# A change to a kernel

A Trainium2 kernel in raw Bass. Each change is traced through the code before it is run; then its result is given, and at the end why.

## The inputs

From the reference program:

~~~python
kernel_name = 'mk_early_fusion_d2_tok_img1024_r4_016a52'
~~~

The reference program's inputs, by name, type and shape:

~~~text
x: float32 [32, 3, 96, 96]
txt: float32 [32, 32, 256]
L0_tok_w: float32 [256, 768]
L0_tok_b: float32 [256]
L0_tok_cls_token: float32 [256]
L0_tok_pos: float32 [37, 256]
L0_attn_WQ: float32 [256, 256]
L0_attn_bQ: float32 [256]
L0_attn_WK: float32 [256, 256]
L0_attn_bK: float32 [256]
L0_attn_WV: float32 [256, 256]
L0_attn_bV: float32 [256]
L0_attn_WO: float32 [16, 256]
L0_attn_bO: float32 [256]
L0_ffn_Wr: float32 [256, 8]
L0_ffn_br: float32 [8]
L0_ffn_W1: float32 [8, 256, 512]
L0_ffn_b1: float32 [8, 512]
L0_ffn_W2: float32 [8, 512, 256]
L0_ffn_b2: float32 [8, 256]
L1_attn_c_attn_w: float32 [256, 768]
L1_attn_c_attn_b: float32 [768]
L1_attn_c_proj_w: float32 [256, 256]
L1_attn_c_proj_b: float32 [256]
L1_ffn_w1: float32 [1024, 256]
L1_ffn_conv_w: float32 [1024, 1, 3]
L1_ffn_conv_b: float32 [1024]
L1_ffn_w2: float32 [256, 1024]
~~~

## The kernel

This version passes the check below. Parts that the changes do not touch are left out, as marked.

~~~python
from contextlib import ExitStack
import numpy as np
import concourse.bass as bass
from concourse import mybir
F32 = mybir.dt.float32
BF16 = mybir.dt.bfloat16
I32 = mybir.dt.int32
ALU = mybir.AluOpType
ACT = mybir.ActivationFunctionType
X = mybir.AxisListType.X
B, T, D = 32, 69, 256
IMG = 37
PAIRS = B // 2
# ... lines 14 to 31 left out
HF = 1024
HFC = HF // 128
# ... lines 34 to 37 left out
BANKS0 = dict(
    a=[("turn_o", 2), ("embed", 0), ("turn_x2", 2), ("logits", 2), ("turn_x", 0), ("rank", 2), ("k", 0)],
    b=[("project", 2), ("turn_e", 0), ("v", 0)],
    c=[("q", 0)],
    d=[("attend0", 1)],
    e=[("scores0", 1), ("scores2", 1)],
    f=[("scores1", 1), ("scores3", 1)],
    g=[("turn_p0", 1), ("turn_p1", 1), ("turn_p2", 1), ("turn_p3", 1)],
)
BANKS0["h"] = BANKS0["g"]
# ... lines 48 to 58 stand in the diff
def reads(s, order, stage, done=False, n=PAIRS):
    at = [name for name, _ in order].index(stage) + (1 if done else 0)
    if not isinstance(s, int):
        return s * len(order) + sum((1 if k < at else 0) - lag for k, (_, lag) in enumerate(order))
    return sum(min(max(s - lag + (1 if k < at else 0), 0), n) for k, (_, lag) in enumerate(order))
def in_tiles(p, k):
    return not isinstance(p, int) or 2 * p + k < TILES
def wait(eng, sem, value):
    if not isinstance(value, int) or value > 0:
        eng.wait_ge(sem, value)
# ... lines 69 to 72 left out
        body(s)
    for s in range(n - 1, n + lags):
        body(s)
# ... lines 76 to 85 stand in the diff
    ctx = ExitStack()
    with ctx:
        def sb(name, shape, dt=F32):
            return ctx.enter_context(nc.sbuf_tensor(name, shape, dt))
# ... lines 90 to 95 stand in the diff
        results = nc.dram_tensor("expert_results", (TILES * 128, D), F32, kind="Internal").ap()
        cf = sb("consts_f32", [128, CF.width])
        cb = sb("consts_bf16", [128, CB.width], BF16)
        ident = cf[:, CF.at("ident")]
# ... lines 100 to 119 left out
        f2 = sb("f2", [128, HFC, D], BF16)
        conv = sb("conv", [128, HFC, 4])
# ... lines 122 to 146 left out
        x2 = sb("x2", [T, 2, D])
        x2t = sb("x2t", [128, KC, 2, TP])
# ... lines 149 to 183 left out
        NW = HFC * 2 * TP
        cut = lambda i: ffn[:, i * NW:(i + 1) * NW].rearrange("p (j b t) -> p j b t", j=HFC, b=2)
        hs, yc, z = cut(0), cut(1), cut(2)
        zb = ffn[:, 3 * NW:3 * NW + NW // 2].bitcast(BF16).rearrange("p (j b t) -> p j b t", j=HFC, b=2)
        f_raw = [sb("f_raw1", [128, KC * HF]), sb("f_raw2", [128, HFC * D])]
        f_abs = sb("f_abs", [128, 2])
        f_mean = sb("f_mean", [128, 2])
# ... lines 191 to 195 left out
        am = sb("am", [T, 2, 2])
        qs = sb("qs", [T, 4, 2])
        diag = sb("diag", [T, 2, 2, T])
        s1b = sb("s1b", [128, 2, T])
        zmax = sb("zmax", [128, 2, T])
        spare = sb("spare", [1, 384], BF16)
        spare_at = {}
        def carry_wait(eng):
            first = 0 if eng is nc.gpsimd else 192
            at = spare_at[first] = (spare_at.get(first, 0) + 1) % 192
            return eng.tensor_tensor(spare[:, first + at:first + at + 1], ones[0:1, 0:1], ones[0:1, 0:1], ALU.mult)
# ... lines 207 to 222 left out
        slots_made = sem("slots_made")
        rows_listed = sem("rows_listed")
        NAMES = ("h_made x_made x_turned q_made k_made v_made scores_made p_turned attended o_turned projected "
                 "x2_made x2_turned var1_made rstd1_made var2_made rstd2_made qbd_made v_ready q_ready "
                 "max_made diff_made prob_made o_made rden_made ln_chain").split()
        LS = [{n: sem(f"{n}_{l}") for n in NAMES} for l in range(2)]
        BS = [{k: sem(f"bank_{k}_read_{l}") for k in "abcdefghi"} for l in range(2)]
        counted = sem("counted")
        table_chain = sem("table_chain")
        tables_made = sem("tables_made")
        gates_made = sem("gates_made")
        logits_exp = sem("logits_exp")
        ffn_w_in = sem("ffn_w_in")
# ... lines 236 to 258 left out
        FN = ("quant_chain quantized diag1_made x2_turned_b spread1_made hidden_made conv_mid conv_prev conv_next tanh_made "
              "z_made zmax_made max_turned diag2_chain spread2_made z_rounded z_int ffn_made out_ready out_stored").split()
        F = {n: sem(f"ffn_{n}") for n in FN}
# ... lines 262 to 265 left out
        def _(sp):
# ... lines 267 to 271 left out
            sp.dma_start(tok_bias[0:1, :], a["cls"].unsqueeze(0)).then_inc(embed_w_in, 16)
# ... lines 273 to 283 left out
            sp.dma_start(wo0[DH:DH + 1, :], a["bo0"].unsqueeze(0)).then_inc(attn0_w_in, 16)
# ... lines 285 to 299 left out
            def store_tokens(p):
                sp.wait_ge(LS[0]["x2_made"], 2 * p + 2)
                sp.dma_start(rows[bass.ds(2 * T * p, 2 * T), :].rearrange("(b t) d -> t b d", b=2),
                             x2[:]).then_inc(rows_stored, 16)
# ... lines 304 to 321 left out
        def _(pool):
# ... lines 323 to 329 left out
            def spread_queries(S, BK, p, at, units):
                for u in units:
# ... lines 332 to 334 left out
                    q = qt[:, m, b, :].rearrange("p (g q) -> p g q", g=NG).unsqueeze(2)
                    pool.tensor_tensor(
                        qbd[u % 2][:], q.broadcast_to([128, NG, HPB, QG]),
                        head_mask.unsqueeze(1).unsqueeze(3).broadcast_to([128, NG, HPB, QG]), ALU.mult,
                    ).then_inc(S["qbd_made"], 1)
            def inverse_deviation(S, which, made, done, p):
                wait(pool, S[made], p + 1)
                pool.tensor_tensor(veps[:, which, :], mv[:, which, :, 1], cf[0:T, CF.at("eps")], ALU.add).then_inc(S[done], 1)
                pool.wait_ge(S[done], 2 * p + 1)
                pool.tensor_tensor(rstd[:, which, :], veps[:, which, :],
                                   cf[0:T, CF.at("minus_half")], ALU.pow).then_inc(S[done], 1)
            def body(s):
                if live(s, 1, PAIRS):
                    spread_queries(S, BS[0], s - 1, reads(s - 1, BANKS0["c"], "q", done=True), (2, 3))
# ... lines 349 to 400 left out
            def body1(s):
# ... lines 402 to 407 left out
                if live(s, 0, PAIRS):
                    wait(pool, S["x_made"], 2 * s + 2)
                    hp = h[:, bass.ds(2 * s, 2), :]
                    pool.tensor_tensor(hp, hp, o_bias1[:].unsqueeze(1).broadcast_to([T, 2, D]), ALU.add).then_inc(bias_added, 1)
# ... lines 412 to 419 left out
        def _(act):
# ... lines 421 to 423 left out
            def softmax_exp(S, p, u):
                act.wait_ge(S["diff_made"], UNITS * p + u + 1)
                wait(act, S["p_turned"], UNITS * p + u - 1)
                act.activation(prob[u % 2][:], diff[u % 2][:], ACT.Exp, scale=DH ** -0.5).then_inc(S["prob_made"], 1)
            def move_pt(S, BK, p, u):
                act.wait_ge(S["p_turned"], UNITS * p + u + 1)
                wait(act, S["attended"], UNITS * p + u - 1)
                act.activation(
                    pt[u % 2][:, :, 0:4, :].rearrange("t h g q -> t g h q"),
                    banks["g"][0:T, 0:4 * SR].rearrange("t (g h q) -> t g h q", g=4, h=HPB), ACT.Copy,
                ).then_inc(BK["g"], 1)
                act.activation(pt[u % 2][:, :, 4, :], banks["h"][0:T, 0:SR].rearrange("t (h q) -> t h q", h=HPB),
                               ACT.Copy).then_inc(BK["h"], 1)
            def move_ot(S, BK, p, L):
                act.wait_ge(S["o_turned"], p + 1)
                wait(act, S["projected"], p)
                if L == 0:
                    act.activation(ot[0:DH + 1, 0, :, 0:T],
                                   banks["a"][0:DH + 1, 0:2 * T].rearrange("p (b t) -> p b t", b=2),
                                   ACT.Copy).then_inc(BK["a"], 1)
                else:
                    act.activation(ot[:, :, :, 0:T],
                                   banks["a"][:, 0:4 * T].rearrange("p (c b t) -> p c b t", c=KC, b=2),
                                   ACT.Copy).then_inc(BK["a"], 1)
            def move_xt(S, BK, p):
                act.wait_ge(S["x_turned"], p + 1)
                wait(act, S["v_made"], p)
                act.activation(xt[:, :, :, 0:T],
                               banks["a"][:, 0:4 * T].rearrange("p (c b t) -> p c b t", c=KC, b=2),
                               ACT.Copy).then_inc(BK["a"], 1)
# ... lines 454 to 469 left out
            def body(s):
                if live(s, 2, PAIRS):
                    move_ot(S, BK, s - 2, 0)
                if live(s, 1, PAIRS):
                    softmax_exp(S, s - 1, 0)
                    softmax_exp(S, s - 1, 1)
                if live(s, 0, PAIRS):
                    act.wait_ge(embedded, s + 1)
                    wait(act, rows_turned, s)
                    act.activation(et[:].rearrange("p c b t -> p (c b t)"), banks["a"][:, 0:KC * 2 * IMG],
                                   ACT.Copy).then_inc(BK["a"], 1)
                if live(s, 1, PAIRS):
                    move_pt(S, BK, s - 1, 0)
                    softmax_exp(S, s - 1, 2)
                    move_pt(S, BK, s - 1, 1)
                    softmax_exp(S, s - 1, 3)
                    move_pt(S, BK, s - 1, 2)
                if live(s, 2, PAIRS):
# ... lines 488 to 490 left out
                    act.activation(x2t[:, :, :, 0:T],
                                   banks["a"][:, 0:4 * T].rearrange("p (c b t) -> p c b t", c=KC, b=2),
                                   ACT.Copy).then_inc(BK["a"], 1)
# ... lines 494 to 506 left out
            def move_x(t, k):
                wait(act, tile_turned, t + 1)
                wait(act, hid_made, t - 1)
                act.activation(xgt[k], banks["a"][:, 0:D], ACT.Copy).then_inc(tile_moved, 1)
# ... lines 511 to 542 left out
            S, BK, order = LS[1], BS[1], BANKS1
            def middle_tap(p, g):
                j0, j1 = GROUPS[g]
                act.wait_ge(BK["c"], reads(p + 2, order["c"], f"hidden{g}", done=True))
                wait(act, F["z_made"], p)
# ... lines 548 to 555 stand in the diff
                wait(act, F["ffn_made"], p)
                act.activation(zb[:, :, :, 0:T], z[:, :, :, 0:T], ACT.Identity,
                               bias=cf[:, CF.at("rounding")][:, 1:2]).then_inc(F["z_int"], 1)
            def body1(s):
                if live(s, 2, PAIRS):
# ... lines 561 to 573 stand in the diff
                if live(s, 0, PAIRS):
                    move_xt(S, BK, s)
                if live(s, 1, PAIRS):
                    softmax_exp(S, s - 1, 3)
# ... lines 578 to 589 stand in the diff
                if live(s, 1, PAIRS):
                    move_pt(S, BK, s - 1, 3)
                if live(s, 2, PAIRS):
# ... lines 593 to 603 stand in the diff
        def _(dve):
            S, BK, order = LS[0], BS[0], BANKS0
            dve.wait_ge(consts_in, 48)
# ... lines 607 to 613 left out
            def norms_before(s, which, order=(("x2", 2), ("x", 0))):
                return reads(s, order, ("x", "x2")[which], done=True)
            def softmax_shift(S, BK, p, u):
# ... lines 617 to 619 left out
                dve.tensor_reduce(rowmax[:, u % 2, :], sc, X, ALU.max).then_inc(S["max_made"], 1)
                wait(dve, S["prob_made"], UNITS * p + u - 1)
                dve.wait_ge(S["max_made"], UNITS * p + u + 1)
                dve.tensor_tensor(diff[u % 2][:], sc, rowmax[:, u % 2, :].unsqueeze(2).broadcast_to([SR, NG, T]),
# ... lines 624 to 634 left out
            def normed(S, which, dst, src, p):
                dve.wait_ge(S[("rstd1_made", "rstd2_made")[which]], 2 * p + 2)
                for b in range(2):
                    dve.tensor_scalar(dst[:, b, :], src(p, b), mv[:, which, b, 0:1], rstd[:, which, b:b + 1],
                                      ALU.subtract, ALU.mult).then_inc(S[("x_made", "x2_made")[which]], 1)
            def attend_out(S, BK, p, b, L):
                dve.wait_ge(S["attended"], UNITS * p + 2 * b + 2)
                o = heads_out[b][:, 0:H * (DH + 1)].rearrange("t (h d) -> t h d", h=H)
                dve.reciprocal(rden[:, b, :], o[:, :, DH]).then_inc(S["rden_made"], 1)
                wait(dve, S["o_turned"], p)
                dve.wait_ge(S["rden_made"], 2 * p + b + 1)
                dve.tensor_tensor(on[:, b, :].rearrange("t (h d) -> t h d", h=H), o[:, :, 0:DH],
                                  rden[:, b, :].unsqueeze(2).broadcast_to([T, H, DH]), ALU.mult).then_inc(BK["di"[b]], 1)
                if L == 0:
                    dve.wait_ge(BK["di"[b]], p + 1)
                    dve.tensor_reduce(zs[:, b, 0:DH], on[:, b, :].rearrange("t (h d) -> t d h", h=H),
                                      X, ALU.add).then_inc(S["o_made"], 1)
            def move_v(S, BK, p, L):
                dve.wait_ge(S["v_made"], p + 1)
                wait(dve, S["attended"], UNITS * p)
                dve.tensor_tensor(
                    vv[:, :, :, 0:DH], banks["b"][0:T, :].rearrange("t (b h d) -> t b h d", b=2, h=H),
                    v_bias[:, L, :].rearrange("t (h d) -> t h d", h=H).unsqueeze(1).broadcast_to([T, 2, H, DH]),
                    ALU.add).then_inc(BK["b"], 1)
            def body(s):
# ... lines 660 to 662 left out
                if live(s, 2, PAIRS):
# ... lines 664 to 668 left out
                    dve.wait_ge(BK["b"], reads(s, order["b"], "project", done=True))
# ... lines 670 to 672 left out
                if live(s, 2, PAIRS):
                    wait(dve, rows_stored, 16 * (s - 2))
                    normed(S, 1, x2, row_of, s - 2)
                if live(s, 0, PAIRS):
                    p = s
                    dve.wait_ge(rows_turned, p + 1)
                    dve.tensor_tensor(h[0:IMG, bass.ds(2 * p, 2), :],
                                      banks["b"][0:IMG, :].rearrange("t (b d) -> t b d", b=2),
                                      base.unsqueeze(1).broadcast_to([IMG, 2, D]), ALU.add).then_inc(BK["b"], 1)
                    dve.wait_ge(text_in, 16 * p + 16)
                    dve.wait_ge(BK["b"], reads(s, order["b"], "turn_e", done=True))
# ... lines 684 to 691 left out
                if live(s, 2, PAIRS):
                    p = s - 2
                    c = Chain(dve, route_chain, p, 9)
                    dve.wait_ge(logits_made, p + 1)
                    at = banks["a"][0:T, 0:2 * E].rearrange("t (b e) -> t b e", b=2)
                    wide = lambda v: v.unsqueeze(2).broadcast_to([T, 2, E])
                    rows = lambda name: cf[0:T, CF.at(name)].unsqueeze(1).broadcast_to([T, 2, E])
                    dve.tensor_tensor(lg[:], at, br[:].unsqueeze(1).broadcast_to([T, 2, E]), ALU.add).then_inc(BK["a"], 1)
                    dve.wait_ge(BK["a"], reads(s, order["a"], "logits", done=True))
                    c(dve.tensor_reduce(lmax[:], lg[:], X, ALU.max))
                    c(dve.tensor_tensor(lrel[:, bass.ds(2 * p, 2), :], lg[:], wide(lmax[:]), ALU.subtract))
                    c(dve.tensor_tensor(cand[:], lg[:], wide(lmax[:]), ALU.is_equal))
                    c(dve.tensor_tensor(cand[:], cand[:], rows("countdown"), ALU.mult))
                    c(dve.tensor_reduce(cmax[:], cand[:], X, ALU.max))
# ... lines 706 to 710 left out
                if live(s, 2, PAIRS):
                    dve.wait_ge(ranked, p + 1)
                    dve.tensor_tensor(rk[:], at, rows("list_start"), ALU.add).then_inc(BK["a"], 1)
                    dve.wait_ge(BK["a"], reads(s, order["a"], "rank", done=True))
                    c(dve.tensor_tensor(rk[:], rk[:], onehot[:, bass.ds(2 * p, 2), :], ALU.mult))
                    c(dve.tensor_reduce(slot[:, bass.ds(2 * p, 2)], rk[:], X, ALU.add))
# ... lines 717 to 726 left out
            c = Chain(dve, table_chain, 0, 22)
            nt = 2 * TPAIRS
            const = lambda name: cf[:, CF.at(name)]
            over_tiles = lambda v: v.unsqueeze(1).broadcast_to([128, nt, E])
            over_experts = lambda v: v.unsqueeze(2).broadcast_to([128, nt, E])
# ... lines 732 to 734 left out
            c(dve.tensor_tensor(step, count[:].unsqueeze(2).broadcast_to([128, E, 18]),
                                const("tile_bounds").unsqueeze(1).broadcast_to([128, E, 18]), ALU.is_gt))
            c(dve.tensor_reduce(tiles_of[:], step, X, ALU.add))
            c(dve.tensor_tensor_scan(tile_end[:], ones[:, 0:E], tiles_of[:], 0.0, ALU.mult, ALU.add))
            c(dve.tensor_tensor(tile_start[:], tile_end[:], tiles_of[:], ALU.subtract))
            c(dve.scalar_tensor_tensor(shift_e[:], tile_start[:], -128.0, const("list_start"), ALU.mult, ALU.add))
            c(dve.tensor_tensor(tab, over_experts(const("tile_no")), over_tiles(tile_end[:]), ALU.is_ge))
            c(dve.tensor_reduce(cols[:, 0, :], tab, X, ALU.add))
# ... lines 743 to 745 left out
            c(dve.tensor_tensor(tab, tab2, over_tiles(shift_e[:]), ALU.mult))
            c(dve.tensor_reduce(cols[:, 2, :], tab, X, ALU.add))
            c(dve.tensor_scalar(cols[:, 1, :], cols[:, 0, :], float(E), None, ALU.is_lt))
            c(dve.scalar_tensor_tensor(cols[:, 2, :], const("tile_no"), 128.0, cols[:, 2, :], ALU.mult, ALU.add))
            c(dve.scalar_tensor_tensor(cols[:, 2, :], cols[:, 2, :], -float(NO_LIST), cols[:, 1, :], ALU.add, ALU.mult))
            dve.tensor_scalar(start_i[:], cols[:, 2, :], float(NO_LIST), None, ALU.add).then_inc(tables_made, 1)
            dve.wait_ge(ffn_abs_added, 1)
            c(dve.tensor_scalar(f_mean[:], banks["b"][:, 0:2], 1.0 / (D * HF), 1e-5, ALU.mult, ALU.max))
            dve.reciprocal(f_inv[:], f_mean[:]).then_inc(ffn_scales_made, 1)
            c(dve.tensor_tensor(lexp_w[:], onehot[:], shift_e[0:T].unsqueeze(1).broadcast_to([T, B, E]), ALU.mult))
            c(dve.tensor_reduce(yrow[:], lexp_w[:], X, ALU.add))
# ... lines 757 to 759 left out
            c(dve.tensor_reduce(gate[:], lexp[:], X, ALU.add))
            dve.reciprocal(gate[:], gate[:]).then_inc(gates_made, 1)
# ... lines 762 to 786 left out
            steps(dve, TPAIRS, 2, tiles)
            dve.wait_ge(attn1_w_in, 16 * 4)
            dve.wait_ge(ffn_w_chain, 6)
# ... lines 790 to 798 stand in the diff
                    banks["c"][:, 0:(j1 - j0) * 2 * TP].rearrange("p (j b t) -> p j b t", b=2, t=TP)[:, :, :, 0:T],
                    s1b[:].unsqueeze(1).broadcast_to([128, j1 - j0, 2, T]), ALU.mult).then_inc(BK["c"], 1)
            def outer_taps(p, g):
                for j in range(*GROUPS[g]):
                    dve.wait_ge(F["conv_mid"], HFC * p + j + 1)
                    dve.scalar_tensor_tensor(yc[:, j, :, 1:T], hs[:, j, :, 0:T - 1], conv[:, j, 0:1],
                                             yc[:, j, :, 1:T], ALU.mult, ALU.add).then_inc(F["conv_prev"], 1)
                for j in range(*GROUPS[g]):
                    dve.wait_ge(F["conv_prev"], HFC * p + j + 1)
                    dve.scalar_tensor_tensor(yc[:, j, :, 0:T - 1], hs[:, j, :, 1:T], conv[:, j, 2:3],
                                             yc[:, j, :, 0:T - 1], ALU.mult, ALU.add).then_inc(F["conv_next"], 1)
            NORMS = (("x", 0), ("x2", 2))
# ... lines 811 to 816 stand in the diff
                    for b in range(2):
                        dve.scalar_tensor_tensor(row_of(p, b), yg[:, b, :], gate[:, bass.ds(2 * p + b, 1)],
                                                 row_of(p, b), ALU.mult, ALU.add).then_inc(h_mixed, 1)
# ... lines 820 to 823 left out
                if live(s, 3, PAIRS):
                    p = s - 3
                    dve.wait_ge(F["tanh_made"], p + 1)
                    dve.scalar_tensor_tensor(z[:, :, :, 0:T].rearrange("p j b t -> p (j b) t"), z[:, :, :, 0:T].rearrange("p j b t -> p (j b) t"), 1.0,
                                             yc[:, :, :, 0:T].rearrange("p j b t -> p (j b) t"), ALU.add, ALU.mult).then_inc(F["z_made"], 1)
                    dve.wait_ge(F["z_made"], p + 1)
                    wait(dve, F["max_turned"], p)
                    dve.tensor_reduce(zmax[:], z[:, :, :, 0:T].rearrange("p j b t -> p b t j"), X, ALU.max,
                                      apply_absolute_value=True).then_inc(F["zmax_made"], 1)
# ... lines 833 to 835 left out
                if live(s, 2, PAIRS):
# ... lines 837 to 842 left out
                    dve.wait_ge(BK["b"], reads(s, order["b"], "project", done=True))
                    moments(S, 1, row_of, p, norms_before(s, 1, NORMS))
                if live(s, 1, PAIRS):
                    softmax_shift(S, BK, s - 1, 2)
# ... lines 847 to 861 stand in the diff
                    wait(dve, F["spread1_made"], p)
                    dve.tensor_tensor(diag[:, 0], ident[0:T, 0:T].unsqueeze(1).broadcast_to([T, 2, T]),
                                      qs[:, 1, :].unsqueeze(2).broadcast_to([T, 2, T]), ALU.mult).then_inc(F["diag1_made"], 1)
# ... lines 865 to 895 stand in the diff
                    for b in range(2):
                        ins = dve.scalar_tensor_tensor(row_of(p, b), banks["b"][0:T, b * D:(b + 1) * D], qs[:, 3, b:b + 1],
                                                       row_of(p, b), ALU.mult, ALU.add)
                        if b == 0:
                            ins.then_inc(F["diag2_chain"], 1)
                            c3.n += 1
                    ins.then_inc(BK["b"], 1)
                    c3.end()
# ... lines 904 to 917 stand in the diff
            mm = nc.tensor.matmul
            S, BK, order = LS[0], BS[0], BANKS0
            pe.wait_ge(consts_in, 48)
# ... lines 921 to 923 left out
            def bank_free(BK, order, s, bank, stage):
                wait(pe, BK[bank], reads(s, order[bank], stage))
            def bank_moved(BK, order, s, bank, stage):
                pe.wait_ge(BK[bank], reads(s, order[bank], stage, done=True))
            def scores(S, BK, order, s, p, u):
                b, m, bank = u // 2, u % 2, "ef"[u % 2]
                pe.wait_ge(S["qbd_made"], UNITS * p + u + 1)
                if u == 0:
                    bank_moved(BK, order, s - 1, "a", "k")
                wait(pe, S["diff_made"], UNITS * p + u - 1)
                sc = banks[bank][0:SR, :]
                for g in range(NG):
                    mm(sc[:, g * T:(g + 1) * T], qbd[u % 2][:, g, :, :].rearrange("p h q -> p (h q)"),
                       kt[:, m, b, 0:T], start=True, stop=False)
                    ins = mm(sc[:, g * T:(g + 1) * T], cb[0:QG, CB.at("query_of_row")],
                             cb[0:QG, CB.at("mask")][:, g * T:(g + 1) * T], start=False, stop=True)
                ins.then_inc(S["scores_made"], 1)
            def turn_p(S, BK, order, s, p, u):
                pe.wait_ge(S["prob_made"], UNITS * p + u + 1)
                for g in range(NG):
                    bank, at = ("g", g) if g < 4 else ("h", 0)
                    if g in (0, 4):
                        bank_free(BK, order, s, bank, f"turn_p{u}")
                    ins = nc.tensor.transpose(banks[bank][0:T, at * SR:(at + 1) * SR], prob[u % 2][:, g, :],
                                              ident[0:SR, 0:SR])
                ins.then_inc(S["p_turned"], 1)
            def attend(S, BK, order, s, p, u):
                b, half = u // 2, u % 2
                bank_moved(BK, order, s, "g", f"turn_p{u}")
                bank_moved(BK, order, s, "h", f"turn_p{u}")
                if u == 0:
                    bank_moved(BK, order, s - 1, "b", "v")
                if half == 0:
                    bank_free(BK, order, s, "di"[b], f"attend{b}")
                for i in range(HPB):
                    hd = half * HPB + i
                    first = (b * H + hd) * (DH + 1)
                    ins = mm(heads_out[b][:, hd * (DH + 1):(hd + 1 + AHEAD) * (DH + 1)],
                             pt[u % 2][:, i, :, :].rearrange("k g q -> k (g q)")[:, 0:T],
                             values_t[:, first:first + (1 + AHEAD) * (DH + 1)], start=True, stop=True)
                ins.then_inc(S["attended"], 1)
            def turn_rows(dst_bank, src):
                for b in range(2):
                    for c in range(KC):
                        at = (c * 2 + b) * T
                        ins = nc.tensor.transpose(banks[dst_bank][:, at:at + T], src[:, b, c * 128:(c + 1) * 128],
                                                  ident[0:T, 0:T])
                return ins
            def queries_or_keys(S, BK, order, s, kind):
                bank, stage = (("c", "q"), ("a", "k"))[kind]
                bank_free(BK, order, s, bank, stage)
# ... lines 975 to 980 left out
            def values(S, BK, order, s):
                bank_free(BK, order, s, "b", "v")
# ... lines 983 to 987 left out
            def body(s):
                if live(s, 1, PAIRS):
                    scores(S, BK, order, s, s - 1, 0)
                if live(s, 2, PAIRS):
                    p = s - 2
                    bank_free(BK, order, s, "a", "turn_o")
                    pe.wait_ge(S["o_made"], 2 * p + 2)
                    for b in range(2):
                        ins = nc.tensor.transpose(banks["a"][0:DH + 1, b * T:(b + 1) * T], zs[:, b, :], ident[0:T, 0:T])
                    ins.then_inc(S["o_turned"], 1)
                if live(s, 1, PAIRS):
                    scores(S, BK, order, s, s - 1, 1)
                if live(s, 2, PAIRS):
                    bank_moved(BK, order, s, "a", "turn_o")
                    bank_free(BK, order, s, "b", "project")
# ... lines 1003 to 1005 left out
                if live(s, 0, PAIRS):
                    pe.wait_ge(patches_in, 16 * s + 16)
                    bank_free(BK, order, s, "a", "embed")
# ... lines 1009 to 1014 left out
                if live(s, 1, PAIRS):
                    turn_p(S, BK, order, s, s - 1, 0)
                    scores(S, BK, order, s, s - 1, 2)
                if live(s, 0, PAIRS):
                    bank_moved(BK, order, s, "a", "embed")
                    bank_free(BK, order, s, "b", "turn_e")
                    mm(banks["b"][:, 0:1], cb[:, CB.at("ones")], cb[:, CB.at("ones")][:, 0:1], start=True, stop=True)
                    for b in range(2):
                        for c in range(KC):
                            ins = nc.tensor.transpose(banks["b"][0:IMG, b * D + c * 128:b * D + (c + 1) * 128],
                                                      et[:, c, b, :], ident)
                    ins.then_inc(rows_turned, 1)
                if live(s, 1, PAIRS):
                    turn_p(S, BK, order, s, s - 1, 1)
                    attend(S, BK, order, s, s - 1, 0)
                    scores(S, BK, order, s, s - 1, 3)
                if live(s, 1, PAIRS):
                    attend(S, BK, order, s, s - 1, 1)
                    turn_p(S, BK, order, s, s - 1, 2)
                if live(s, 2, PAIRS):
                    pe.wait_ge(S["x2_made"], 2 * (s - 2) + 2)
                    bank_free(BK, order, s, "a", "turn_x2")
                    turn_rows("a", x2).then_inc(S["x2_turned"], 1)
                if live(s, 1, PAIRS):
                    attend(S, BK, order, s, s - 1, 2)
                    turn_p(S, BK, order, s, s - 1, 3)
                if live(s, 2, PAIRS):
                    bank_moved(BK, order, s, "a", "turn_x2")
# ... lines 1043 to 1047 left out
                if live(s, 0, PAIRS):
                    bank_free(BK, order, s, "a", "turn_x")
                    pe.wait_ge(S["x_made"], 2 * s + 2)
                    turn_rows("a", xn).then_inc(S["x_turned"], 1)
                if live(s, 1, PAIRS):
                    attend(S, BK, order, s, s - 1, 3)
                if live(s, 0, PAIRS):
                    bank_moved(BK, order, s, "a", "turn_x")
                    queries_or_keys(S, BK, order, s, 0)
                if live(s, 2, PAIRS):
# ... lines 1058 to 1060 left out
                    bank_free(BK, order, s, "a", "rank")
# ... lines 1062 to 1076 left out
            bank_free(BK, order, PAIRS + LAGS, "b", "project")
# ... lines 1078 to 1083 left out
            def turn_tile(t, k, loads):
                wait(pe, gathered[k], loads)
                wait(pe, tile_moved, t)
                for c in range(KC):
                    ins = nc.tensor.transpose(banks["a"][:, c * 128:(c + 1) * 128], xg[k][:, c * 128:(c + 1) * 128], ident)
# ... lines 1089 to 1097 left out
            def turn_hidden(t, k):
                wait(pe, hid_biased, t + 1)
                wait(pe, hid_moved, t - 1)
                for c in range(HC):
                    ins = nc.tensor.transpose(banks["gh"[k]][:, c * 128:(c + 1) * 128], hpre[k][:, c * 128:(c + 1) * 128], ident)
# ... lines 1103 to 1130 left out
            S, BK, order = LS[1], BS[1], BANKS1
            pe.wait_ge(attn1_w_in, 16 * 4)
            pe.wait_ge(clears_done, 5)
            pe.wait_ge(ffn_w_chain, 6)
            pe.wait_ge(y_biased, TILES)
# ... lines 1136 to 1141 stand in the diff
                    for c in range(KC):
                        ins = mm(banks["c"][:, (j - j0) * 2 * TP:(j - j0 + 1) * 2 * TP], f1[:, c, j * 128:(j + 1) * 128],
                                 x2tb[:, c, :, :].rearrange("p b t -> p (b t)"), start=c == 0, stop=c == KC - 1)
                ins.then_inc(F["hidden_made"], 1)
            def body1(s):
                if live(s, 1, PAIRS):
                    scores(S, BK, order, s, s - 1, 0)
                if live(s, 2, PAIRS):
# ... lines 1150 to 1160 stand in the diff
                    for b in range(2):
                        for c in range(KC):
                            ins = mm(banks["b"][0:T, b * D:(b + 1) * D], ot[:, c, b, 0:T], wo1[:, c, :],
# ... lines 1164 to 1198 stand in the diff
                    bank_free(BK, order, s, "a", "turn_x2")
                    at = banks["a"][:].bitcast(BF16)
                    for b in range(2):
                        for c in range(KC):
                            o = (c * 2 + b) * TP
                            ins = nc.tensor.transpose(at[:, o:o + T], xq[:, b, c * 128:(c + 1) * 128],
# ... lines 1205 to 1222 stand in the diff
                    bank_free(BK, order, s, "b", "ffn_out")
                    for b in range(2):
                        for j in range(HFC):
                            ins = mm(banks["b"][0:T, b * D:(b + 1) * D], zb[:, j, b, 0:T], f2[:, j, :],
# ... lines 1227 to 1235 stand in the diff
class Columns:
    def __init__(self, **parts):
        self.parts = {k: np.asarray(v, np.float32) for k, v in parts.items()}
# ... lines 1239 to 1249 left out
def rows_of(v, n=128):
    return np.broadcast_to(np.asarray(v, np.float32)[None, :], (n, len(v)))
_p = np.arange(128)
CF = Columns(
    ident=np.eye(128),
# ... lines 1255 to 1265 left out
CB = Columns(
# ... lines 1267 to 1269 left out
    before=np.arange(T)[:, None] < np.arange(T)[None, :],
    ones=np.ones((128, 128)),
    ident=np.eye(128),
)
def laid_out(x):
# ... lines 1275 to 1282 left out
    return {
# ... lines 1284 to 1308 left out
        "conv": np.ascontiguousarray(np.concatenate(
            [f(x["L1_ffn_conv_w"])[:, 0, :], f(x["L1_ffn_conv_b"])[:, None]], 1).reshape(HFC, 128, 4).transpose(1, 0, 2)),
# ... lines 1311 to 1322 left out
~~~

## The check

Each version is built for the chip and then run in the instruction-level simulator with its race detector on. The run must end, and the outputs must be finite and agree with the reference within bounds. A version can fail by a data race, a semaphore race, a deadlock, NaN or inf, wrong values, a read of memory that it has not written, or a refusal by the build. The simulator fills memory that was never written with NaN and refuses most reads of bytes that still belong to an earlier tile.

## Change 1, to the kernel above

~~~diff
--- before.py
+++ after.py
@@ -48,11 +48,12 @@
 BANKS0["i"] = [("attend1", 1)]
 BANKS1 = dict(
     BANKS0,
-    a=[("turn_o", 2), ("turn_max", 3), ("turn_x", 0), ("spread2", 3), ("turn_x2", 2), ("spread1", 2), ("k", 0)],
-    b=[("project", 2), ("ffn_out", 3), ("v", 0)],
-    c=[("q", 0), ("hidden0", 2), ("hidden1", 2), ("hidden2", 2)],
+    a=[("turn_o", 2), ("turn_x", 0), ("turn_x2", 2), ("k", 0)],
+    b=[("project", 2), ("spread2", 3), ("ffn_out", 3), ("v", 0)],
+    c=[("turn_max", 3), ("q", 0), ("hidden0", 2), ("hidden1", 2), ("hidden2", 2), ("hidden3", 2)],
+    d=[("attend0", 1), ("spread1", 2)],
 )
-GROUPS = [(0, 3), (3, 6), (6, 8)]
+GROUPS = [(0, 2), (2, 4), (4, 6), (6, 8)]
 LAGS1 = 3
 def live(s, lag, n):
     return not isinstance(s, int) or 0 <= s - lag < n
@@ -76,10 +77,14 @@
 class Chain:
     def __init__(self, eng, sem, item, k):
         self.eng, self.sem, self.first, self.k, self.n = eng, sem, item * k, k, 0
-    def __call__(self, ins):
+    def put(self, ins):
         self.n += 1
         ins.then_inc(self.sem, 1)
+    def written(self):
         self.eng.wait_ge(self.sem, self.first + self.n)
+    def __call__(self, ins):
+        self.put(ins)
+        self.written()
     def end(self):
         assert self.n == self.k, (self.n, self.k)
 def program(nc, a, out):
@@ -90,6 +95,8 @@
         def sem(name):
             return ctx.enter_context(nc.semaphore(name))
         banks = {k: ctx.enter_context(nc.psum_tensor(f"bank_{k}", [128, 512], F32)) for k in "abcdefgh"}
+        turned_max = banks["c"][0:T, 0:2 * 128].rearrange("t (b n) -> t b n", b=2)
+        spread_cols = [banks["d"][:, 0:2 * T], banks["b"][:, 0:2 * T]]
         heads_out = [banks["d"][0:T, :], banks["h"][0:T, SR:]]
         rows = nc.dram_tensor("expert_rows", (ROWS + 1, D), F32, kind="Internal").ap()
         lists = nc.dram_tensor("expert_lists", (E * CAP + 128, 1), I32, kind="Internal").ap()
@@ -548,8 +555,8 @@
                 for j in range(j0, j1):
                     act.activation(yc[:, j, :, 0:T], hs[:, j, :, 0:T], ACT.Identity, bias=conv[:, j, 3:4],
                                    scale=conv[:, j, 1:2]).then_inc(F["conv_mid"], 1)
-            def round_z(p, s):
-                act.wait_ge(BK["a"], reads(s, order["a"], "spread2", done=True))
+            def round_z(p):
+                act.wait_ge(BK["b"], reads(p + 3, order["b"], "spread2", done=True))
                 act.activation(z[:, :, :, 0:T], z[:, :, :, 0:T], ACT.Identity,
                                bias=cf[:, CF.at("rounding")][:, 0:1]).then_inc(F["z_rounded"], 1)
                 wait(act, F["z_rounded"], p + 1)
@@ -561,13 +568,13 @@
                     move_ot(S, BK, s - 2, 1)
                 if live(s, 1, PAIRS):
                     softmax_exp(S, s - 1, 0)
+                    softmax_exp(S, s - 1, 1)
                 if live(s, 3, PAIRS):
                     p = s - 3
                     wait(act, F["conv_next"], HFC * (p + 1))
                     wait(act, F["z_int"], p)
                     act.activation(z[:, :, :, 0:T], yc[:, :, :, 0:T], ACT.Tanh, scale=0.5).then_inc(F["tanh_made"], 1)
                 if live(s, 1, PAIRS):
-                    softmax_exp(S, s - 1, 1)
                     move_pt(S, BK, s - 1, 0)
                     softmax_exp(S, s - 1, 2)
                     move_pt(S, BK, s - 1, 1)
@@ -578,12 +585,10 @@
                     move_pt(S, BK, s - 1, 2)
                 if live(s, 0, PAIRS):
                     move_q(S, BK, s, 1)
-                if live(s, 3, PAIRS):
-                    round_z(s - 3, s)
                 if live(s, 2, PAIRS):
                     p = s - 2
                     act.wait_ge(S["x2_turned"], p + 1)
-                    wait(act, F["hidden_made"], 3 * p)
+                    wait(act, F["hidden_made"], len(GROUPS) * p)
                     act.activation(x2tb[:, :, :, 0:T],
                                    banks["a"][:].bitcast(BF16)[:, 0:KC * 2 * TP].rearrange("p (c b t) -> p c b t", c=KC, b=2)[:, :, :, 0:T],
                                    ACT.Copy).then_inc(BK["a"], 1)
@@ -593,11 +598,15 @@
                     p = s - 2
                     act.wait_ge(F["spread1_made"], p + 1)
                     wait(act, BK["c"], reads(s, order["c"], "hidden0"))
-                    act.activation(s1b[:], banks["a"][:, 0:2 * T].rearrange("p (b t) -> p b t", b=2), ACT.Copy).then_inc(BK["a"], 1)
+                    act.activation(s1b[:], spread_cols[0].rearrange("p (b t) -> p b t", b=2), ACT.Copy).then_inc(BK["d"], 1)
+                if live(s, 3, PAIRS):
+                    round_z(s - 3)
+                if live(s, 2, PAIRS):
+                    middle_tap(s - 2, 0)
                 if live(s, 0, PAIRS):
                     move_k(S, BK, s, 1)
                 if live(s, 2, PAIRS):
-                    for g in range(len(GROUPS)):
+                    for g in range(1, len(GROUPS)):
                         middle_tap(s - 2, g)
             steps(act, PAIRS, LAGS1, body1)
         @block.vector
@@ -790,9 +799,9 @@
             S, BK, order = LS[1], BS[1], BANKS1
             def scale_hidden(p, g):
                 j0, j1 = GROUPS[g]
-                dve.wait_ge(F["hidden_made"], 3 * p + g + 1)
+                dve.wait_ge(F["hidden_made"], len(GROUPS) * p + g + 1)
                 if g == 0:
-                    dve.wait_ge(BK["a"], reads(p + 2, order["a"], "spread1", done=True))
+                    dve.wait_ge(BK["d"], reads(p + 2, order["d"], "spread1", done=True))
                 wait(dve, F["conv_mid"], HFC * p)
                 dve.tensor_tensor(
                     hs[:, j0:j1, :, 0:T],
@@ -811,6 +820,8 @@
             def body1(s):
                 if live(s, 1, PAIRS):
                     softmax_shift(S, BK, s - 1, 0)
+                if live(s, 3, PAIRS):
+                    outer_taps(s - 3, 3)
                 if live(s, 0, PAIRS):
                     p = s
                     dve.wait_ge(y_gathered, 32 * p + 32)
@@ -847,15 +858,47 @@
                 if live(s, 2, PAIRS):
                     p = s - 2
                     normed(S, 1, x2, row_of, p)
-                    c = Chain(dve, F["quant_chain"], p, 6)
-                    dve.wait_ge(S["x2_made"], 2 * p + 2)
-                    c(dve.tensor_reduce(am[:, 0, :], x2[:], X, ALU.max, apply_absolute_value=True))
-                    c(dve.tensor_scalar(am[:, 0, :], am[:, 0, :], 1e-5, None, ALU.max))
-                    c(dve.reciprocal(qs[:, 0, :], am[:, 0, :]))
-                    c(dve.tensor_scalar(qs[:, 0, :], qs[:, 0, :], 127.0, None, ALU.mult))
+                c = c3 = None
+                if live(s, 2, PAIRS):
+                    c = Chain(dve, F["quant_chain"], s - 2, 6)
+                    dve.wait_ge(S["x2_made"], 2 * (s - 2) + 2)
+                    c.put(dve.tensor_reduce(am[:, 0, :], x2[:], X, ALU.max, apply_absolute_value=True))
+                if live(s, 3, PAIRS):
+                    c3 = Chain(dve, F["diag2_chain"], s - 3, 6)
+                    dve.wait_ge(F["max_turned"], s - 3 + 1)
+                    dve.tensor_reduce(am[:, 1, :], turned_max, X, ALU.max).then_inc(BK["c"], 1)
+                if c:
+                    c.written()
+                    c.put(dve.tensor_scalar(am[:, 0, :], am[:, 0, :], 1e-5, None, ALU.max))
+                if c3:
+                    dve.wait_ge(BK["c"], reads(s, order["c"], "turn_max", done=True))
+                    c3.put(dve.tensor_scalar(am[:, 1, :], am[:, 1, :], 2e-5, None, ALU.max))
+                if c:
+                    c.written()
+                    c.put(dve.reciprocal(qs[:, 0, :], am[:, 0, :]))
+                if c3:
+                    c3.written()
+                    c3.put(dve.reciprocal(qs[:, 2, :], am[:, 1, :]))
+                if c:
+                    c.written()
+                    c.put(dve.tensor_scalar(qs[:, 0, :], qs[:, 0, :], 127.0, None, ALU.mult))
+                if c3:
+                    c3.written()
+                    c3.put(dve.tensor_scalar(qs[:, 2, :], qs[:, 2, :], 127.0, None, ALU.mult))
+                if c:
+                    c.written()
                     for b in range(2):
                         ins = dve.tensor_scalar(x2[:, b, :], x2[:, b, :], qs[:, 0, b:b + 1], MAGIC, ALU.mult, ALU.add)
-                    c(ins)
+                    c.put(ins)
+                if c3:
+                    c3.written()
+                    wait(dve, F["spread2_made"], s - 3)
+                    c3.put(dve.tensor_tensor(diag[:, 1], ident[0:T, 0:T].unsqueeze(1).broadcast_to([T, 2, T]),
+                                             qs[:, 2, :].unsqueeze(2).broadcast_to([T, 2, T]), ALU.mult))
+                    c3.put(dve.tensor_scalar(qs[:, 3, :], am[:, 1, :], f_mean[0:T, 1:2], 1.0 / 254.0, ALU.mult, ALU.mult))
+                if c:
+                    p = s - 2
+                    c.written()
                     wait(dve, S["x2_turned"], p)
                     dve.tensor_scalar(xq[:], x2[:], -MAGIC, 127.0, ALU.add, ALU.min).then_inc(F["quantized"], 1)
                     c(dve.tensor_scalar(qs[:, 1, :], am[:, 0, :], f_mean[0:T, 0:1], 1.0 / 127.0, ALU.mult, ALU.mult))
@@ -865,31 +908,23 @@
                     c.end()
                 if live(s, 1, PAIRS):
                     softmax_shift(S, BK, s - 1, 3)
-                if live(s, 3, PAIRS):
-                    p = s - 3
-                    c3 = Chain(dve, F["diag2_chain"], p, 6)
-                    dve.wait_ge(F["max_turned"], p + 1)
-                    dve.tensor_reduce(am[:, 1, :], banks["a"][0:T, 0:256].rearrange("t (b n) -> t b n", b=2), X,
-                                      ALU.max).then_inc(BK["a"], 1)
-                    dve.wait_ge(BK["a"], reads(s, order["a"], "turn_max", done=True))
-                    c3(dve.tensor_scalar(am[:, 1, :], am[:, 1, :], 2e-5, None, ALU.max))
-                    c3(dve.reciprocal(qs[:, 2, :], am[:, 1, :]))
-                    c3(dve.tensor_scalar(qs[:, 2, :], qs[:, 2, :], 127.0, None, ALU.mult))
-                    c3(dve.tensor_scalar(qs[:, 3, :], am[:, 1, :], f_mean[0:T, 1:2], 1.0 / 254.0, ALU.mult, ALU.mult))
-                    c3(dve.tensor_tensor(diag[:, 1], ident[0:T, 0:T].unsqueeze(1).broadcast_to([T, 2, T]),
-                                         qs[:, 2, :].unsqueeze(2).broadcast_to([T, 2, T]), ALU.mult))
                 if live(s, 1, PAIRS):
                     attend_out(S, BK, s - 1, 0, 1)
                 if live(s, 3, PAIRS):
                     p = s - 3
                     dve.wait_ge(F["spread2_made"], p + 1)
                     dve.tensor_tensor(z[:, :, :, 0:T], z[:, :, :, 0:T],
-                                      banks["a"][:, 0:2 * T].rearrange("p (b t) -> p b t", b=2).unsqueeze(1).broadcast_to([128, HFC, 2, T]),
-                                      ALU.mult).then_inc(BK["a"], 1)
+                                      spread_cols[1].rearrange("p (b t) -> p b t", b=2).unsqueeze(1).broadcast_to([128, HFC, 2, T]),
+                                      ALU.mult).then_inc(BK["b"], 1)
                 if live(s, 2, PAIRS):
                     scale_hidden(s - 2, 0)
+                    scale_hidden(s - 2, 1)
+                    outer_taps(s - 2, 0)
                 if live(s, 1, PAIRS):
                     attend_out(S, BK, s - 1, 1, 1)
+                if live(s, 2, PAIRS):
+                    scale_hidden(s - 2, 2)
+                    outer_taps(s - 2, 1)
                 if live(s, 3, PAIRS):
                     p = s - 3
                     dve.wait_ge(F["ffn_made"], p + 1)
@@ -904,14 +939,10 @@
                     dve.wait_ge(BK["b"], reads(s, order["b"], "ffn_out", done=True))
                     carry_wait(dve).then_inc(F["out_ready"], 1)
                 if live(s, 2, PAIRS):
-                    scale_hidden(s - 2, 1)
-                    outer_taps(s - 2, 0)
-                    scale_hidden(s - 2, 2)
-                    outer_taps(s - 2, 1)
+                    scale_hidden(s - 2, 3)
+                    outer_taps(s - 2, 2)
                 if live(s, 0, PAIRS):
                     move_v(S, BK, s, 1)
-                if live(s, 2, PAIRS):
-                    outer_taps(s - 2, 2)
             steps(dve, PAIRS, LAGS1, body1)
         @block.tensor
         def _(pe):
@@ -1136,6 +1167,8 @@
             def spread(bank_cols, rows):
                 return mm(bank_cols, ones[0:T, :], rows.rearrange("t b n -> t (b n)"), start=True, stop=True)
             def hidden_group(p, g, s):
+                if g == 0:
+                    bank_moved(BK, order, s, "a", "turn_x2")
                 bank_free(BK, order, s, "c", f"hidden{g}")
                 j0, j1 = GROUPS[g]
                 for j in range(j0, j1):
@@ -1150,11 +1183,10 @@
                     p = s - 2
                     bank_free(BK, order, s, "a", "turn_o")
                     for b in range(2):
-                        pe.wait_ge(BK["di"[b]], p + 1)
+                        pe.wait_ge(BK["di"[b]], reads(s - 1, order["di"[b]], f"attend{b}", done=True))
                     turn_rows("a", on).then_inc(S["o_turned"], 1)
                 if live(s, 1, PAIRS):
                     scores(S, BK, order, s, s - 1, 1)
-                    turn_p(S, BK, order, s, s - 1, 0)
                 if live(s, 2, PAIRS):
                     bank_moved(BK, order, s, "a", "turn_o")
                     bank_free(BK, order, s, "b", "project")
@@ -1164,35 +1196,34 @@
                                      start=c == 0, stop=c == KC - 1)
                     ins.then_inc(S["projected"], 1)
                 if live(s, 1, PAIRS):
+                    turn_p(S, BK, order, s, s - 1, 0)
                     scores(S, BK, order, s, s - 1, 2)
                     attend(S, BK, order, s, s - 1, 0)
                     turn_p(S, BK, order, s, s - 1, 1)
                 if live(s, 3, PAIRS):
                     p = s - 3
                     pe.wait_ge(F["zmax_made"], p + 1)
-                    bank_free(BK, order, s, "a", "turn_max")
+                    bank_free(BK, order, s, "c", "turn_max")
                     for b in range(2):
-                        ins = nc.tensor.transpose(banks["a"][0:T, b * 128:(b + 1) * 128], zmax[:, b, :], ident)
+                        ins = nc.tensor.transpose(turned_max[:, b, :], zmax[:, b, :], ident)
                     ins.then_inc(F["max_turned"], 1)
-                if live(s, 1, PAIRS):
-                    scores(S, BK, order, s, s - 1, 3)
-                    attend(S, BK, order, s, s - 1, 1)
                 if live(s, 0, PAIRS):
                     bank_free(BK, order, s, "a", "turn_x")
                     pe.wait_ge(S["x_made"], 2 * s + 2)
                     turn_rows("a", xn).then_inc(S["x_turned"], 1)
                 if live(s, 1, PAIRS):
-                    turn_p(S, BK, order, s, s - 1, 2)
+                    scores(S, BK, order, s, s - 1, 3)
                 if live(s, 0, PAIRS):
                     bank_moved(BK, order, s, "a", "turn_x")
                     queries_or_keys(S, BK, order, s, 0)
+                if live(s, 1, PAIRS):
+                    attend(S, BK, order, s, s - 1, 1)
+                    turn_p(S, BK, order, s, s - 1, 2)
                 if live(s, 3, PAIRS):
                     p = s - 3
-                    pe.wait_ge(F["diag2_chain"], 6 * p + 5)
-                    bank_free(BK, order, s, "a", "spread2")
-                    spread(banks["a"][:, 0:2 * T], diag[:, 1]).then_inc(F["spread2_made"], 1)
-                if live(s, 1, PAIRS):
-                    attend(S, BK, order, s, s - 1, 2)
+                    pe.wait_ge(F["diag2_chain"], 6 * p + 4)
+                    bank_free(BK, order, s, "b", "spread2")
+                    spread(spread_cols[1], diag[:, 1]).then_inc(F["spread2_made"], 1)
                 if live(s, 2, PAIRS):
                     p = s - 2
                     pe.wait_ge(F["quantized"], p + 1)
@@ -1205,18 +1236,23 @@
                                                       cb[0:T, CB.at("ident")][:, 0:T])
                     ins.then_inc(S["x2_turned"], 1)
                 if live(s, 1, PAIRS):
+                    attend(S, BK, order, s, s - 1, 2)
                     turn_p(S, BK, order, s, s - 1, 3)
                 if live(s, 2, PAIRS):
                     p = s - 2
                     pe.wait_ge(F["diag1_made"], p + 1)
-                    bank_free(BK, order, s, "a", "spread1")
-                    spread(banks["a"][:, 0:2 * T], diag[:, 0]).then_inc(F["spread1_made"], 1)
+                    bank_free(BK, order, s, "d", "spread1")
+                    spread(spread_cols[0], diag[:, 0]).then_inc(F["spread1_made"], 1)
+                if live(s, 2, PAIRS):
+                    hidden_group(s - 2, 0, s)
                 if live(s, 0, PAIRS):
                     queries_or_keys(S, BK, order, s, 1)
                 if live(s, 2, PAIRS):
-                    hidden_group(s - 2, 0, s)
+                    hidden_group(s - 2, 1, s)
                 if live(s, 1, PAIRS):
                     attend(S, BK, order, s, s - 1, 3)
+                if live(s, 2, PAIRS):
+                    hidden_group(s - 2, 2, s)
                 if live(s, 3, PAIRS):
                     p = s - 3
                     pe.wait_ge(F["z_int"], p + 1)
@@ -1227,9 +1263,7 @@
                                      start=j == 0, stop=j == HFC - 1)
                     ins.then_inc(F["ffn_made"], 1)
                 if live(s, 2, PAIRS):
-                    hidden_group(s - 2, 1, s)
-                if live(s, 2, PAIRS):
-                    hidden_group(s - 2, 2, s)
+                    hidden_group(s - 2, 3, s)
                 if live(s, 0, PAIRS):
                     values(S, BK, order, s)
             steps(pe, PAIRS, LAGS1, body1)
~~~

### Trace

1. The diff, hunk by hunk.
- Bank orders: a is turn_o, turn_x, turn_x2, k. b gains spread2, c gains turn_max and hidden3, d gains spread1. GROUPS becomes four pairs.
- `Chain` is split into `put` and `written`.
- `turned_max` (bank c, 69 partitions, 256 columns) and `spread_cols` (138 columns each of d and b) are named.
- ACT: `round_z` waits on bank b; exp 1 moves before tanh; `hidden_made` is scaled by `len(GROUPS)`; s1b reads d; `round_z` and tap 0 move.
- DVE: group counts change; `outer_taps(s - 3, 3)` moves into the next trip; the two chains interleave; z is scaled from b; scale and tap calls are reordered.
- PE: `hidden_group` 0 gains a wait; turn_o waits by `reads`; turn_max and the spreads change banks; turn_p, scores 3, attend and hidden groups are reordered.

2. Are the bank counts right for d, which DVE and ACT both increment? At s=5, attend0 waits for (s-1)+(s-2)=7. `spread1` waits for 8, and `scale_hidden` waits for `reads(p + 2, ..., done=True)`=9. PE writes spread1 only after attend_out(0) has incremented, and the next attend0 only after s1b has. The increments therefore alternate. turn_o at s=5 waits for 2·4-2=6, namely four attend0 reads plus two spread1 reads. Pair 3 is the fourth attend0, so `on` is complete. With static s=2 the value is 1, which also matches.

3. Bank c at s=5: turn_max waits for 2 turn_max reads, 5 q reads and 4·3 hidden reads, 19 in all. DVE's reduce makes it 20, which is the value of `reads(s, order["c"], "turn_max", done=True)`. PE writes q only after that, ACT makes it 21, and the four hidden reads bring 25. The next turn_max, at s=6, waits for 3+6+16=25. The writers in PE code run turn_max, q, hidden0, 1, 2, 3, the listed order. In the tail, s=PAIRS+2=18, only turn_max is live and the clamped sums hold.

4. Bank b: project, spread2, ffn_out and v follow that order on PE, and DVE makes each increment. spread2 is written after the project read, and ffn_out after z was multiplied from it. `round_z` uses `reads(p + 3, ...)` with p=s-3, the same trip. No two engines meet in this bank.

5. Does the chain split leave a read-after-write open? The Trainium skill warns that two consecutive VectorE operations may read stale data without a semaphore. c runs reduce, `written`, max, `written`, reciprocal, `written`, 127, `written`, x2, `written`, xq. Each `written` uses the chain's own count, even with a c3 instruction between. c has five puts plus one call, 6. c3 has max, reciprocal, 127, diag and qs3, 5, and the b==0 add makes 6, so both `end` assertions hold. am[:,1] is covered by the bank c wait before its first use.

6. qs[:,3] is put without `written`, and the output `scalar_tensor_tensor` reads it later. Is that ordered? The z multiply is issued on DVE after that put and increments BK["b"]. ACT's `round_z` waits on it, z_int follows, PE's ffn_out waits on z_int, and DVE waits on `ffn_made`. The skill gives VectorE a strict FIFO queue, and the kernel already covers earlier work by a later increment, as in the x2 pair where only b=1 increments. Completion of the later multiply covers qs3. PE's wait for `6 * p + 4` covers diag, now the fourth put.

7. Do s1b, x2tb, yc and hs keep their guards? s1b waits for all bank c reads before hidden0, which includes hidden3 of the previous trip. x2tb waits for `hidden_made` of 4p, and hidden0 now waits for the bank a move. yc is rewritten by `middle_tap` only after `z_made` reaches p, with p=s-2, so pair s-3 has been consumed. hs is rewritten by DVE after conv_mid 8p and after its wait for `tanh_made`, whose tanh waits for the conv_next increments of `outer_taps(s - 3, 3)`. That tap call waits for conv_mid of j=6,7, made by ACT at the end of the previous trip. tanh waits for `HFC * (p + 1)`, which the call supplies before z. The final trip s=18 still runs it for pair 15.

8. Can ACT and DVE block each other over exp 1 and tanh? exp 1 needs diff from softmax_shift 1, and DVE's z step needs tanh, which is now behind exp 1. If shift 1 stood after z the cycle would close. Its call is in left-out lines, either 820-823 before z or 833-835 after it. The four earlier lines have room for an h_mixed wait, moments and a two-line shift. The printed lines do not decide this, so it remains a risk, not a finding.

9. Walk one steady trip for deadlock. PE does scores0, turn_o, scores1, project, turn_p0, scores2, attend0 (after move_pt 0, behind tanh), turn_p1 (after exp 1), turn_max (after zmax) and turn_x. These need only DVE work up to zmax and normed x. DVE then passes shift 2 and normed x2 and reads turn_max, which frees q. Pool must supply rstd2 before it waits for q of the same trip; that order is left out. scores3, q, attend1, turn_p2, spread2 and turn_x2 follow, with the diag and xq writes ahead of shift 3 on DVE.

10. Continue the trip. exp 3 follows shift 3, move_pt 2 follows turn_p2, then move_q and x2tb. attend2, turn_p3 and spread1 follow; spread1 needs attend_out 0, which needs attend1, already issued. ACT's s1b and `round_z` need spread1 and the z multiply, both available; tap 0 needs scale 0, behind hidden0 and s1b. DVE's scale 1 needs hidden1, behind k on PE; k needs only the x2tb move. attend_out 1 needs attend3 after hidden1. hidden2 needs scale 1. ffn_out needs z_int and hidden3 needs scale 2, which precedes the ffn read. `values` needs the ffn read, and move_v comes last. No cycle appears in the printed order.

11. Operands: the transposes to `turned_max` are fp32 into PSUM, DVE reads one PSUM tensor per instruction, and ACT reads d from PSUM. A pair of hidden columns groups takes 4·TP columns, less than the previous 6·TP. spread starts with `start=True`, and d's old attend data is already read. Each new read has a writer in the same trip.

12. The riskiest new access is spread1 in bank d between two attends; `bank_free(BK, order, s, "d", "spread1")` and the attend0 wait close it. The remaining doubt is the unseen position of softmax_shift 1 and Pool's order, which would produce a deadlock. The printed lines point to a pass.

Verdict before the run: it passes the check (chance of passing: 80 in 100).

### Result

The version passed the check.

## Why change 1 passed

A near version failed with a data race:

~~~text
RaceCondition: Single-core race (core 0)
READ(x2t) without proper synchronization with prior op WRITE(x2t) which is Activation instruction #460, but this READ is only synchronized with Activation instructions through #459.
Prior Instruction I-1313 : ACT Activation wait:S[x2_turned_1]>=1 out=[dt.bfloat16@x2t_set:[[560, 128], [70, 4], [1, 69]]] in=[dt.bfloat16@bank_a_set:[[1024, 128], [70, 4], [1, 69]], 0, 1, 0] func=ActivationFunctionType.Copy  update:S[bank_a_read_1]++1
[cut]
~~~

From that version to this one (the hunks that bear on the fault; 13 others are left out):

~~~diff
--- before.py
+++ after.py
@@ -1172,4 +1168,6 @@
                 return mm(bank_cols, ones[0:T, :], rows.rearrange("t b n -> t (b n)"), start=True, stop=True)
             def hidden_group(p, g, s):
+                if g == 0:
+                    bank_moved(BK, order, s, "a", "turn_x2")
                 bank_free(BK, order, s, "c", f"hidden{g}")
                 j0, j1 = GROUPS[g]
~~~

The weakest place is `hidden_group(s - 2, 0, s)`, which reads `x2tb`. In the kernel before change 1, `spread1` sat in bank a after `turn_x2`, so its `bank_free` on "a" already made PE wait for ACT's `x2tb` copy before `hidden0`. Change 1 moves `spread1` to bank d and puts `hidden_group` 0 ahead of `queries_or_keys(S, BK, order, s, 1)`, whose bank a wait now comes too late.

The new line `bank_moved(BK, order, s, "a", "turn_x2")` restores the order. At s=2 it waits for 1 + 3 + 1 + 2 = 7 reads of bank a. Only 6 of these can precede the copy.

The near version lacks that line. Its message names the ACT copy out of bank a, with `wait:S[x2_turned_1]>=1`, as the unordered write. The reader is likely `hidden0` of pair 0; the message does not print it. #459 is likely `move_q`, which `hidden0`'s bank c wait covers. That the tile printed as x2t is `x2tb`'s storage is also likely; its declaration is left out.

The rule is the message's: a read must be synchronized with the ACT write before it. The bank sums of d, c and b also agree with the issue order.

On a chip. No chip run of this version is shown, and a pass in the simulator leaves that open.

The trace in hindsight. The forecast was right. Step 7 decided it: "hidden0 now waits for the bank a move" is the line that the near version lacks. Step 12 ranked bank d as the riskiest access, but the near run shows the `x2tb` read.

Step 11 is false in "Each new read has a writer in the same trip": the moved `outer_taps(s - 3, 3)` reads `hs` and `yc` groups written in the preceding trip, as step 7 itself says.

Step 6 infers completion from a strict FIFO queue. The skill page says the DRAIN is no data-visibility fence, though one intervening DVE op removed the stale read it measured. The pass settles this for the checker only.

Steps 8 and 9 rested on left-out lines (shift 1, Pool's order); the pass settles both deadlock doubts.

To carry over. When a stage moves to another PSUM bank or ahead of another stage, list which SBUF reads its old bank wait also ordered, and check that each still has a wait before the first read.
